# A change to a kernel

A Trainium2 kernel in raw Bass. Each change is traced through the code before it is run; then its result is given, and at the end why.

## The inputs

From the reference program:

~~~python
kernel_name = 'mk_decoder_preln_d1_seqx_r4_a8ff14'
~~~

The reference program's inputs, by name, type and shape:

~~~text
x: float32 [8, 512, 256]
ctx_1024: float32 [8, 512, 256]
L0_attn_Wqkv: float32 [256, 768]
L0_attn_bqkv: float32 [768]
L0_attn_Wln: float32 [256, 256]
L0_attn_bln: float32 [256]
L0_xattn_Wq: float32 [1024, 256]
L0_xattn_bq: float32 [1024]
L0_xattn_Wk: float32 [1024, 256]
L0_xattn_bk: float32 [1024]
L0_xattn_Wv: float32 [1024, 256]
L0_xattn_bv: float32 [1024]
L0_xattn_Wo: float32 [256, 1024]
L0_xattn_bo: float32 [256]
L0_ffn_router_w: float32 [256, 16]
L0_ffn_router_b: float32 [16]
L0_ffn_w1: float32 [16, 256, 512]
L0_ffn_b1: float32 [16, 512]
L0_ffn_w2: float32 [16, 512, 256]
L0_ffn_b2: float32 [16, 256]
~~~

## The kernel

This version passes the check below. Parts that the changes do not touch are left out, as marked.

~~~python
from contextlib import ExitStack
import numpy as np
import concourse.bass as bass
from concourse import mybir
F32 = mybir.dt.float32
F32R = mybir.dt.float32r
BF16 = mybir.dt.bfloat16
I32 = mybir.dt.int32
ACT = mybir.ActivationFunctionType
ALU = mybir.AluOpType
AX = mybir.AxisListType
P = 128
B, S, D = 8, 512, 256
N_TILES = S // P
KC = D // P
# ... lines 16 to 23 left out
RT = ROWS // P
# ... lines 25 to 33 left out
ID, GATE = D, D + 1
# ... lines 35 to 38 left out
NY, NT = 3, 5
ADD_STEP = 16 * RT
ADDS_FROM = 16 * N_TILES * TOPK * ((B - 1) // NY)
LN_EPS, EPS_SUM, EPS_NORM = 1e-5, 1e-7, 1e-12
# ... lines 43 to 53 left out
    def of(self, event):
        assert self.order[self.given] == event, (self.sem, self.order[self.given], event)
        self.given += 1
        return self.sem
class Waits:
    def __init__(self, engine):
        self.engine, self.passed = engine, {}
    def wait_ge(self, signal, event, when=True):
        if when and self.passed.get(id(signal), 0) < signal.value[event]:
            self.engine.wait_ge(signal.sem, signal.value[event])
            self.passed[id(signal)] = signal.value[event]
class Phase:
    def __init__(self, nc, stack, sems, name):
        self.nc, self.stack, self.sems, self.name = nc, stack, sems, name
    def sb(self, name, shape, dtype=F32):
        return self.stack.enter_context(self.nc.sbuf_tensor(f"{self.name}_{name}", shape, dtype))
    def bank(self, name):
# ... lines 71 to 79 left out
        sb = lambda name, shape, dtype=F32: stack.enter_context(nc.sbuf_tensor(f"ahead_{name}", shape, dtype))
# ... lines 81 to 83 left out
        self.bqT, self.bkT, self.bvT = (sb(name, [P, PAIRS]) for name in ("bqT", "bkT", "bvT"))
# ... lines 85 to 94 left out
        sb = lambda name, shape, dtype=F32: stack.enter_context(nc.sbuf_tensor(f"kept_{name}", shape, dtype))
        self.xn3 = sb("xn3", [P, N_TILES, PAY])
        self.rows_i = [sb(f"rows{i}", [P, N_TILES, TOPK], I32) for i in range(2)]
        self.x_in = [sb(f"x{i}", [P, RT, PAY]) for i in range(2)]
# ... lines 99 to 103 left out
class Tables:
# ... lines 105 to 113 left out
    def count_tiles(self, dve, w, done, part, kept, count):
        one, tiles, cum = (self.scr[:, i, :] for i in range(3))
        mult, add, sub = ALU.mult, ALU.add, ALU.subtract
# ... lines 117 to 130 left out
        for at, (first, n) in LATE_W2:
# ... lines 132 to 141 left out
    def find_owners(self, dve, w, done, part, number, kept):
        one, tiles, cum, hit = (self.scr[:, i, :] for i in range(4))
        owner, before, row, some, meets_1, meets_2, used = (self.of_tile[:, i:i + 1] for i in range(7))
        mult, add, sub = ALU.mult, ALU.add, ALU.subtract
# ... lines 146 to 151 left out
        dve.tensor_reduce(before, tiles, AX.X, add).then_inc(done.of("before"), 1)
# ... lines 153 to 162 left out
    def find_rows(self, dve, w, done, part, number, kept, count, ahead=None):
        cum = self.scr[:, 2, :]
        owner, before, row, some, meets_1, meets_2, used = (self.of_tile[:, i:i + 1] for i in range(7))
        mult, add, sub = ALU.mult, ALU.add, ALU.subtract
# ... lines 167 to 201 left out
            dve.tensor_tensor(kept.used[:, 1:E], cum[:, 1:E], cum[:, 0:E - 1], op=sub).then_inc(done.of("part"), 1)
# ... lines 203 to 207 left out
    def give_out(self, dve, done, part, bank, ahead, routing):
# ... lines 209 to 211 left out
        for back in (1, 2):
            skip = back if part == 0 else 0
            dve.tensor_tensor(routing["landed"][back - 1][:, first + skip:first + n], bank[0:1, (1 + back) * P + skip:(1 + back) * P + n],
                              ahead.landed_before[:, first + skip - back:first + n - back], op=ALU.add
                              ).then_inc(done.of(("landed", back)), 1)
def split3(a, b):
    (ah, al), (bh, bl) = a, b
    return ((al, bh), (ah, bl), (ah, bh))
def f32(ap):
    return ap.bitcast(F32)
def row_of(vector, n):
    return vector.rearrange("(a n) -> a n", a=1).broadcast_to([P, n])
def over_tiles(row, tiles):
    return row.rearrange("p (a c) -> p a c", a=1).broadcast_to([P, tiles, row.shape[1]])
def over_columns(ap, n):
    return ap.rearrange("p (t a) -> p t a", a=1).broadcast_to([P, ap.shape[1], n])
def first_attention(nc, sems, d, x1_dram, W, ahead, routing):
    with ExitStack() as stack:
        p = Phase(nc, stack, sems, "a1")
        sb, signal, landed = p.sb, p.counts, p.landed
        cols = lambda name, n=D: sb(name, [P, N_TILES, n])
        pair = lambda name, shape: tuple(sb(f"{name}_{part}", shape, F32R) for part in ("hi", "lo"))
        x1_both = sb("x1_both", [P, 2, N_TILES * D])
# ... lines 235 to 255 stand in the diff
        sq_q, sq_k, sq4 = [cols(f"sq_q{i}") for i in range(2)], cols("sq_k"), sb("sq4", [P, D])
        s2 = [sb(f"s2_{i}", [P, N_TILES, 2]) for i in range(2)]
        s4, qf = [sb(f"s4_{i}", [P, N_TILES]) for i in range(2)], sb("qf", [P, N_TILES])
        k2, k4, k2s = cols("k2"), cols("k4"), pair("k2s", [P, N_TILES, D])
        knorm, k4_rows = sb("knorm", [P, KC]), sb("k4_rows", [P, 2, D])
        T = [p.bank(f"T{i}") for i in range(2)]
        work = [p.bank(f"work{i}") for i in range(4)]
        KV, NB = p.bank("KV"), p.bank("NB")
        chunks = [(name, c) for name in W for c in range(KC)]
        batches, inputs = list(range(B)), list(range(B + 1))
        halves = [(b, u) for b in batches for u in range(2)]
        tiles = [(b, t) for b in batches for t in range(N_TILES)]
# ... lines 268 to 274 stand in the diff
        const = signal("const", ["zero", "ident"])
        ones_set = signal("ones_set", ["zeros_qk", "ones_qk", "power", "ones", "half"])
# ... lines 277 to 285 stand in the diff
        xT_pe, xT_hi, xT_lo = (signal(n, in_blocks) for n in ("xT_pe", "xT_hi", "xT_lo"))
        work_pe, work_ev = signal("work_pe", turns), signal("work_ev", [key for key in turns if key[0] != "qk"])
        v_hi, v_lo, xb_ev = (signal(n, halves) for n in ("v_hi", "v_lo", "xb_ev"))
        squared = signal("squared", [(b, t, part) for b, t in tiles for part in ("k", "q", "q4")])
        s2_eps, s2_inv, k2_ev = (signal(n, halves) for n in ("s2_eps", "s2_inv", "k2_ev"))
# ... lines 291 to 299 stand in the diff
        chunk_hi, chunk_lo = signal("chunk_hi", range(len(chunks))), signal("chunk_lo", range(len(chunks)))
        x1_back, ctx_in, ctx_hi, ctx_lo = landed("x1_back", [0]), landed("ctx_in", [0]), signal("ctx_hi", [0]), signal("ctx_lo", [0])
        small_in = landed("small_in", ["bqT", "bkT", "bvT", "bo", "rw", "rb"])
# ... lines 303 to 305 left out
        x_of = lambda b: x_in[b % 3] if b < B else ahead.x1_0
        chunk_of = lambda b: b - 1 if 1 <= b <= len(chunks) else None
        def sync(sp):
            w = Waits(sp)
            load = lambda b: sp.dma_start(x_in[b % 3][:], d['x'][b].rearrange("(t p) c -> p t c", p=P)
                                          ).then_inc(x_loaded[b % 3].of(b), 16)
# ... lines 312 to 318 stand in the diff
            load(1)
            w.wait_ge(b2_zero, 0)
            for i, at in enumerate(GATE_AT):
                sp.dma_start(b2[at:at + E], d['b2']).then_inc(b2_in.of(i), 16)
            for name, tile in (("bq", ahead.bqT), ("bk", ahead.bkT), ("bv", ahead.bvT)):
                sp.dma_start(tile[:], d[name].rearrange("(k p) -> p k", p=P), allow_slow_non_contiguous=True
                             ).then_inc(small_in.of(name + "T"), 16)
            sp.dma_start(ahead.bo, row_of(d['bo'], D)).then_inc(small_in.of("bo"), 16)
            sp.dma_start(ahead.rw[:], rows('router_w')).then_inc(small_in.of("rw"), 16)
            sp.dma_start(ahead.rb[:], row_of(d['router_b'], E)).then_inc(small_in.of("rb"), 16)
            for b in range(B + 1):
                k = chunk_of(b)
                if k is not None:
                    name, c = chunks[k]
                    w.wait_ge(w_lo, "wvT")
                    w.wait_ge(chunk_lo, k - 1, k >= 1)
                    sp.dma_start(chunk_in, d[name][c * P:(c + 1) * P, :]).then_inc(chunk_loaded.of(k), 16)
                if b == len(chunks) + 1:
                    w.wait_ge(chunk_lo, len(chunks) - 1)
                    sp.dma_start(ahead.ctx32[:], rows_of_ctx(0)).then_inc(ctx_in.of(0), 16)
# ... lines 339 to 347 left out
        def tensor(pe, project_early):
            w = Waits(pe)
            def turn(key):
                i = turn_at[key]
                before = turns[i - 4] if i >= 4 else None
                if before is not None and before[0] == "qk":
                    w.wait_ge(squared, (*before[1:], "q"))
                elif before is not None:
                    w.wait_ge(work_ev, before)
                return bank_of(key)
            def transpose_x(b):
                w.wait_ge(x_norm, b)
                for c in range(KC):
                    w.wait_ge(sqT_hi, (b - 2, c), b >= 2)
                    w.wait_ge(sqT_lo, (b - 2, c), b >= 2)
                    w.wait_ge(xT_lo, (b - 1, c), b == 1)
                    for t in range(N_TILES):
                        m = pe.transpose(T[c][:, t * P:(t + 1) * P], xn[:, t, c * P:(c + 1) * P], ident[:])
                    m.then_inc(xT_pe.of((b, c)), 1)
            def combine_weights():
                w.wait_ge(w_lo, "wvT")
                for c in range(KC):
                    for k in range(KC):
                        for i, (a, ww) in enumerate(split3(WvT, Wln)):
                            m = pe.matmul(KV[:, c * D:(c + 1) * D], a[:, k, c * P:(c + 1) * P], ww[:, k, :],
                                          start=(k == 0 and i == 0), stop=(k == KC - 1 and i == 2))
                m.then_inc(vl_pe.of("weight"), 1)
                w.wait_ge(w_lo, "bvB")
                for k in range(KC):
                    for i, (a, ww) in enumerate(split3(bvB, Wln)):
# ... lines 378 to 411 stand in the diff
                        w.wait_ge(xT_hi, (b, c))
                        w.wait_ge(xT_lo, (b, c))
                        for t in range(N_TILES):
                            m = pe.transpose(T[c][:, t * P:(t + 1) * P], sq_q[done % 2][:, t, c * P:(c + 1) * P], ident[:])
                        m.then_inc(sqT_pe.of((done, c)), 1)
# ... lines 417 to 464 stand in the diff
                    w.wait_ge(kvl_hi, (done, KC - 1))
                    w.wait_ge(kvl_lo, (done, KC - 1))
                    for u in range(2):
                        bank = turn(("y", done, u))
                        for t in (2 * u, 2 * u + 1):
                            for c in range(KC):
                                for i, (a, ww) in enumerate(split3(sqT, kvl)):
                                    m = pe.matmul(bank[:, (t % 2) * D:(t % 2 + 1) * D], a[:, c, t * P:(t + 1) * P],
                                                  ww[:, c, :], start=(c == 0 and i == 0),
                                                  stop=(c == KC - 1 and i == 2))
                        m.then_inc(work_pe.of(("y", done, u)), 1)
# ... lines 476 to 482 stand in the diff
            def square(b, u):
                w.wait_ge(sqT_pe, (b - 2, KC - 1), b >= 2)
                w.wait_ge(qf_ev, b - 2, b >= 2)
                w.wait_ge(k2_ev, (b - 1, u), b >= 1)
                for t in (2 * u, 2 * u + 1):
                    w.wait_ge(work_pe, ("qk", b, t))
                    act.activation(sq_k[:, t, :], bank_of(("qk", b, t))[:, D:512], ACT.Square, accum_out=s2[b % 2][:, t, 1:2]
                                   ).then_inc(squared.of((b, t, "k")), 1)
                    act.activation(sq_q[b % 2][:, t, :], bank_of(("qk", b, t))[:, 0:D], ACT.Square, accum_out=s2[b % 2][:, t, 0:1]
                                   ).then_inc(squared.of((b, t, "q")), 1)
                    w.wait_ge(squared, (b, t, "q"))
                    act.activation(sq4[:], sq_q[b % 2][:, t, :], ACT.Square, accum_out=s4[b % 2][:, t:t + 1]
# ... lines 495 to 503 stand in the diff
                w.wait_ge(kv_pe, b - 1, b >= 1)
                act.activation(k2s[0][:, ts, :], k2[:, ts, :], ACT.Copy).then_inc(k2_hi.of((b, u)), 1)
            def fourth(b, u):
                ts = slice(2 * u, 2 * u + 2)
# ... lines 508 to 514 stand in the diff
            act.activation(warm[:], power[:], ACT.Identity)
            w.wait_ge(wqkv_in, "in")
            w.wait_ge(w_mean_of, "neg")
# ... lines 518 to 525 stand in the diff
            act.activation(WvT[0][:], wvT32, ACT.Copy).then_inc(w_hi.of("wvT"), 1)
            w.wait_ge(bvT_in, "in")
            act.activation(bvB[0], over_columns(bvT[:], P), ACT.Copy).then_inc(w_hi.of("bvB"), 1)
            transpose_x(0)
            for b in range(B + 1):
# ... lines 531 to 537 stand in the diff
                    split_v(b, 0)
                if done >= 0:
                    w.wait_ge(work_pe, ("y", done - 1, 1) if done >= 1 else None, done >= 1)
# ... lines 541 to 549 stand in the diff
                if k is not None:
                    name, c = chunks[k]
                    w.wait_ge(chunk_loaded, k)
                    w.wait_ge(chunk_scaled, k, name == "WqT")
                    act.activation(W[name][0][:, c, :], chunk_in, ACT.Copy).then_inc(chunk_hi.of(k), 1)
                if b == len(chunks) + 1:
                    w.wait_ge(ctx_in, 0)
                    act.activation(ahead.cT0[0][:], ahead.ctx32[:], ACT.Copy).then_inc(ctx_hi.of(0), 1)
                if b < B:
# ... lines 559 to 568 stand in the diff
                if b < B:
                    split_v(b, 1)
                    split_k(b, 1)
                    fourth(b, 1)
        def vector(dve):
            w = Waits(dve)
            sub, add, mult = ALU.subtract, ALU.add, ALU.mult
# ... lines 576 to 587 left out
            def normalise(b):
                w.wait_ge(x_rstd, b)
                w.wait_ge(xT_pe, (b - 1, KC - 1), b >= 1)
                for t in range(N_TILES):
# ... lines 592 to 609 stand in the diff
                w.wait_ge(squared, (b, 2 * u + 1, "q4"))
                dve.tensor_scalar(inv[:, ts, :], inv[:, ts, :], EPS_SUM, None, add).then_inc(s2_eps.of((b, u)), 1)
                w.wait_ge(s2_eps, (b, u))
                dve.reciprocal(inv[:, ts, :], inv[:, ts, :]).then_inc(s2_inv.of((b, u)), 1)
# ... lines 614 to 620 left out
            def add_fourth(b):
                w.wait_ge(k4_ev, (b, 1))
                w.wait_ge(nb_pe, b - 1, b >= 1)
                dve.tensor_tensor(k4_rows[:], k4[:, 0:2, :], k4[:, 2:4, :], op=add).then_inc(k4_sum.of(b), 1)
            def split_k(b, u):
                ts = slice(2 * u, 2 * u + 2)
                w.wait_ge(kv_pe, b - 1, b >= 1)
                w.wait_ge(k2_hi, (b, u))
                dve.tensor_tensor(k2s[1][:, ts, :], k2[:, ts, :], f32(k2s[0][:, ts, :]), op=sub).then_inc(k2_lo.of((b, u)), 1)
# ... lines 630 to 667 left out
            def center_bias():
                hi_row, lo_row = slice(0, 1), slice(HD // 2, HD // 2 + 1)
                w.wait_ge(bqkv_in, "in")
                dve.tensor_reduce(b_mean[:], bias[:, 0:512].rearrange("p (j n) -> p j n", j=2), AX.X, add
                                  ).then_inc(b_mean_of.of("sum"), 1)
                w.wait_ge(b_mean_of, "sum")
                dve.tensor_scalar(b_mean[:], b_mean[:], -1.0 / D, None, mult).then_inc(b_mean_of.of("neg"), 1)
                w.wait_ge(b_mean_of, "neg")
                for j in range(2):
                    i = dve.tensor_scalar(bias[:, j * D:(j + 1) * D], bias[:, j * D:(j + 1) * D], b_mean[:, j:j + 1], None, add)
                i.then_inc(b_mean_of.of("centered"), 1)
                w.wait_ge(b_mean_of, "centered")
                w.wait_ge(ones_set, "ones_qk")
                dve.tensor_copy(bias_qk[hi_row, :], bias[hi_row, 0:512]).then_inc(b_mean_of.of("hi"), 1)
                dve.tensor_copy(bias_qk[lo_row, :], bias[lo_row, 0:512]).then_inc(b_mean_of.of("again"), 1)
                w.wait_ge(b_mean_of, "again")
                dve.tensor_tensor(bias_qk[lo_row, :], bias[lo_row, 0:512], f32(bias_qk[lo_row, :]), op=sub
                                  ).then_inc(b_mean_of.of("lo"), 1)
                dve.tensor_copy(ones_r[:], ones_qk[:]).then_inc(b_mean_of.of("ones"), 1)
            center_bias()
            find_mean(0)
            w.wait_ge(wqkv_in, "in")
            dve.tensor_reduce(w_mean[:], stage[:, :, 0:512].rearrange("p k (j n) -> p k j n", j=2), AX.X, add
                              ).then_inc(w_mean_of.of("sum"), 1)
            w.wait_ge(w_mean_of, "sum")
# ... lines 693 to 706 stand in the diff
            w.wait_ge(w_hi, "wvT")
            dve.tensor_tensor(WvT[1][:], wvT32, f32(WvT[0][:]), op=sub).then_inc(w_lo.of("wvT"), 1)
            w.wait_ge(w_hi, "bvB")
            dve.tensor_tensor(bvB[1], over_columns(bvT[:], P), f32(bvB[0]), op=sub).then_inc(w_lo.of("bvB"), 1)
            find_mean(1)
            for b in range(B + 1):
                done = b - 1
                if done >= 0:
                    add_fourth(done)
# ... lines 716 to 729 stand in the diff
                    get_b2_ready()
                if b == 2:
# ... lines 732 to 736 left out
                if done >= 0:
                    w.wait_ge(work_pe, ("y", done - 1, 1) if done >= 1 else None, done >= 1)
                    for c in range(KC):
                        w.wait_ge(sqT_hi, (done, c))
                        dve.tensor_tensor(sqT[1][:, c, :], T[c][:], f32(sqT[0][:, c, :]), op=sub).then_inc(sqT_lo.of((done, c)), 1)
                if b < B:
# ... lines 743 to 752 stand in the diff
                    w.wait_ge(nb_pe, done)
                    w.wait_ge(kvl_hi, (done - 1, KC - 1), done >= 1)
                    dve.tensor_scalar(knorm[:], NB[:, 0:4].rearrange("p (c j) -> p c j", j=2)[:, :, 0], EPS_NORM ** 2, None, ALU.max
# ... lines 756 to 771 stand in the diff
                    take_y(done, 0)
# ... lines 773 to 776 left out
        def gpsimd(pool):
# ... lines 778 to 781 left out
            def add_x(b, u):
# ... lines 783 to 794 stand in the diff
                               pattern=[[-1, P]], channel_multiplier=1).then_inc(const.of("ident"), 1)
            pool.memset(f32(bias_qk[:]), 0.0).then_inc(ones_set.of("zeros_qk"), 1)
            pool.memset(ones_qk[:], 1.0).then_inc(ones_set.of("ones_qk"), 1)
            pool.memset(power[:], -0.5).then_inc(ones_set.of("power"), 1)
            pool.memset(ones[:], 1.0).then_inc(ones_set.of("ones"), 1)
# ... lines 800 to 820 left out
                pool.memset(ahead.sentinel[:, :, i_:i_ + 1], float(-1 - i_))
# ... lines 822 to 827 stand in the diff
                    add_x(b, 0)
                if 1 <= b < B:
                    find_mean(b + 1)
                if done >= 0:
                    w.wait_ge(kn_max, done)
                    pool.tensor_tensor(knorm[:], knorm[:], power[:, 0:KC], op=ALU.pow).then_inc(kn_inv.of(done), 1)
                k = chunk_of(b)
                if k is not None:
# ... lines 836 to 838 left out
                    pool.tensor_tensor(lo, chunk_in, f32(hi), op=ALU.subtract).then_inc(chunk_lo.of(k), 1)
                if b == len(chunks) + 1:
                    w.wait_ge(ctx_hi, 0)
                    pool.tensor_tensor(ahead.cT0[1][:], ahead.ctx32[:], f32(ahead.cT0[0][:]), op=ALU.subtract).then_inc(ctx_lo.of(0), 1)
                if b == B:
                    w.wait_ge(x_norm, B)
                    w.wait_ge(small_in, "rb")
                    pool.tensor_tensor(ahead.x1_0[:], ahead.x1_0[:], over_tiles(ahead.bo, N_TILES), op=ALU.add).then_inc(bo_added.of(0), 1)
                if b < B:
# ... lines 848 to 853 stand in the diff
ROWS_OF = {3: (3,), 2: (2,), 1: (1, 0)}
PROB_AT = {3: 0, 2: 512, 1: 896, 0: 1152}
# ... lines 856 to 859 left out
TURNS = (((0, (0,)),), ((0, (1, 3)),), ((1, (0,)),), ((1, (1, 3)),), ((0, (2,)), (1, (2,))))
# ... lines 861 to 864 left out
OF_LOAD = {e_: i for i, (first, last) in enumerate(LOAD_W2) for e_ in range(first, last)}
# ... lines 866 to 880 left out
def attention_plan():
    plan = [("begin", None), ("project_k", 0), ("project_v", (0, 0)), ("project_q", 0), ("project_v", (0, 1))]
    high_w2, low_w2 = ((lambda *mine, step=step: [(step, e_) for e_ in mine]) for step in ("high_w2", "low_w2"))
    for n in range(B * PAIRS + 1):
        b, p = divmod(n, PAIRS)
        done, coming = b - 1, b + 1
        turns = [("turn", (n - 1, i)) for i in range(len(TURNS))] if n >= 1 else []
# ... lines 888 to 939 left out
        for step, at in steps:
# ... lines 941 to 946 left out
def cross_attention(nc, sems, spent, d, x1_dram, x1_stored, out, rows_dram, routing, W, projecting, ahead, kept, hold, plan):
    with ExitStack() as stack:
        p = Phase(nc, stack, sems, "xa")
        sb, signal, landed = p.sb, p.counts, p.landed
# ... lines 951 to 953 left out
        cols = lambda n: sb(n, [P, N_TILES, D])
        ident, xn, ctx32, power = ahead.ident, ahead.xn, ahead.ctx32, ahead.power
        bqT, bkT, bvT, bo, rw, rb = ahead.bqT, ahead.bkT, ahead.bvT, ahead.bo, ahead.rw, ahead.rb
# ... lines 957 to 964 left out
        xT = ahead.xT0
# ... lines 966 to 982 left out
        own = lambda name, shape, dtype=F32: heads.enter_context(nc.sbuf_tensor(f"xa_{name}", shape, dtype))
# ... lines 984 to 998 left out
        batches = list(range(B))
        coming = batches[1:]
        blocks, coming_blocks = ([(b, c) for b in bs for c in range(KC)] for bs in (batches, coming))
# ... lines 1002 to 1006 left out
        turns = [(n, i) for n in pairs for i in range(len(TURNS))]
# ... lines 1008 to 1044 left out
        bank_of, turn = {}, 0
        freed_by, alone_after, last_alone = [], {}, (s_exp, (B * PAIRS - 1, 1, 1))
        for step, at in plan:
# ... lines 1048 to 1057 left out
        def bank(step, at):
# ... lines 1059 to 1061 left out
        def sync(sp, w, step, at):
# ... lines 1063 to 1074 left out
            elif step == "fill":
                part, e_ = at
# ... lines 1077 to 1079 left out
                rows = rows_dram[first:last, :].rearrange("(n p a) c -> p n a c", p=P, a=RT)
# ... lines 1081 to 1096 left out
        def tensor(pe, w, step, at):
# ... lines 1098 to 1164 left out
            elif step == "turn":
                n, turn = at
# ... lines 1167 to 1176 left out
            elif step == "weigh":
                pair = at
# ... lines 1179 to 1249 left out
        def scalar(act, w, step, at):
# ... lines 1251 to 1276 left out
            elif step == "soften":
# ... lines 1278 to 1282 left out
                for odd in range(2):
                    for i in ROWS_OF[blk]:
                        col, width = SCORE_COL[i], (i + 1) * P
                        m = act.activation(prob[n % 2][:, odd, PROB_AT[i]:PROB_AT[i] + width],
                                           SB[slot[at]][:, odd, col:col + width], ACT.Exp,
                                           bias=nmax[n % 2][:, i, odd:odd + 1], accum_out=sums[n % 2][:, i, odd:odd + 1])
                    m.then_inc(s_exp.of((n, blk, odd)), 1)
            elif step == "turn":
                n, turn = at
# ... lines 1292 to 1351 left out
        def vector(dve, w, step, at):
# ... lines 1353 to 1411 left out
            elif step == "even":
# ... lines 1413 to 1417 left out
                for odd in range(2):
                    for i in ROWS_OF[blk]:
                        part = prob[n % 2][:, odd, PROB_AT[i]:PROB_AT[i] + (i + 1) * P]
                        m = dve.tensor_scalar(part, part, sums[n % 2][:, i, odd:odd + 1], None, ALU.mult)
                m.then_inc(s_norm.of(at), 1)
            elif step == "output":
                b, g, u = at
                ts, x = slice(2 * u, 2 * u + 2), x1[b % 2]
# ... lines 1426 to 1460 left out
                dve.tensor_reduce(red[:], pr, AX.X, ALU.add).then_inc(r_dve.of((b, "sum")), 1)
# ... lines 1462 to 1493 left out
                dve.tensor_tensor(gate, pr, over_columns(red[:], E), op=ALU.mult).then_inc(r_dve.of((b, "weight")), 1)
# ... lines 1495 to 1512 left out
            elif step == "add_b2":
                b, u = at
                ts = slice(2 * u, 2 * u + 2)
# ... lines 1516 to 1553 left out
        def gpsimd(pool, w, step, at):
# ... lines 1555 to 1586 left out
            elif step == "scatter":
                b, part, n, blk = at
# ... lines 1589 to 1601 left out
CHAIN_AT, CHAIN_END = 6, 15
LATE_ROOM = 552
def experts(nc, sems, d, rows_dram, out, routing, held, ahead, kept, gone):
    with ExitStack() as stack:
        p = Phase(nc, stack, sems, "ex")
        sb, signal, landed = p.sb, p.counts, p.landed
# ... lines 1608 to 1621 left out
        x_in = [*kept.x_in, *(xn3[:].rearrange("p (i a) c -> p i a c", a=RT)[:, i] for i in range(2))]
        w1, xT = [w1_of(0), w1_1], [xT_of(0), xT1]
        y.append(y_of(2))
        XB = [p.bank(f"X{i}") for i in range(2)]
        HB = [p.bank(f"H{i}") for i in range(4)]
# ... lines 1627 to 1643 left out
        bank_of = {j: 0 if CHAIN_AT <= j < CHAIN_END else j % 2 for j in tiles}
# ... lines 1645 to 1675 left out
        def tensor(pe, w, step, j):
# ... lines 1677 to 1693 left out
            elif step == "hidden":
# ... lines 1695 to 1702 left out
                for u in range(FC // 2):
                    bank = HB[2 * (j % 2) + u]
# ... lines 1705 to 1726 left out
        def scalar(act, w, step, j):
# ... lines 1728 to 1747 left out
            elif step == "results":
# ... lines 1749 to 1752 left out
                for a in range(RT):
                    w.wait_ge(y_pe, (j, a))
                    act.activation(y[j % NY][:, a, :], YB[a][:, 0:D], ACT.Copy,
                                   scale=tail[j % NT][:, a, bass.ds(own + GATE - D, 1)]).then_inc(y_ev.of((j, a)), 1)
# ... lines 1757 to 1820 left out
    sb = lambda n, shape, dt=F32: stack.enter_context(nc.sbuf_tensor("routing_" + n, shape, dt))
# ... lines 1822 to 1824 left out
def decoder_layer(nc, d, out):
    with ExitStack() as stack:
# ... lines 1827 to 1832 left out
        cT0, xT0 = (tuple(projecting.enter_context(nc.sbuf_tensor(f"ahead_{name}_{part}", [P, KC, S], F32R, side="right"))
# ... lines 1834 to 1837 left out
        first = early.enter_context(nc.semaphore("first"))
# ... lines 1839 to 1915 left out
~~~

## The check

Each version is built for the chip and then run in the instruction-level simulator with its race detector on. The run must end, and the outputs must be finite and agree with the reference within bounds. A version can fail by a data race, a semaphore race, a deadlock, NaN or inf, wrong values, a read of memory that it has not written, or a refusal by the build. The simulator fills memory that was never written with NaN and refuses most reads of bytes that still belong to an earlier tile.

## Change 1, to the kernel above

~~~diff
--- before.py
+++ after.py
@@ -235,21 +235,21 @@
         ident, power, xn = ahead.ident, ahead.power, ahead.xn
         chunk_in = ahead.ctx32[:].rearrange("p k s -> p (k s)")
         wln32, wvT32 = (chunk_in[:, i * KC * D:(i + 1) * KC * D].rearrange("p (k n) -> p k n", k=KC) for i in range(2))
-        Wall = pair("wall", [P, KC, 2 * 512])
-        Wln, kvT, kvl = (pair(name, [P, KC, D]) for name in ("wln", "kvT", "kvl"))
-        WvT, bvB = kvT, tuple(part[:, :, 0:P] for part in kvl)
-        bias, bvT, bln = sb("bias", [P, 2 * 512]), sb("bvT", [P, KC]), sb("bln", [P, D])
+        Wall = pair("wall", [P, KC, 3 * D])
+        Wln, WvT, kvl = (pair(name, [P, KC, D]) for name in ("wln", "wvT", "kvl"))
+        bvB = tuple(part[:, :, 0:P] for part in kvl)
+        bias, bvT, bln, bvl = sb("bias", [P, 512]), sb("bvT", [P, KC]), sb("bln", [P, D]), sb("bvl", [P, D])
         w_mean, b_mean = sb("w_mean", [P, KC, 2]), sb("b_mean", [P, 2])
         x_in = [cols(f"x{i}") for i in range(3)]
         x1 = [x1_both[:, i, :].rearrange("p (t c) -> p t c", c=D) for i in range(2)]
-        stage = x1_both[:].rearrange("p i n -> p (i n)")[:, 0:KC * 768].rearrange("p (k n) -> p k n", k=KC)
+        stage = x1_both[:].rearrange("p i n -> p (i n)")[:, 0:KC * 512].rearrange("p (k n) -> p k n", k=KC)
         stats, mv = sb("ln_stats", [P, N_TILES, 6]), sb("ln_mv", [P, N_TILES, 2])
         rstd = sb("ln_rstd", [P, N_TILES])
         ones, half = sb("ones", [P, 2]), sb("half", [P, N_TILES])
         identb, maskb = sb("identb", [P, P], BF16), sb("maskb", [P, P], BF16)
         b2, b2_hi = sb("b2", [P, D]), sb("b2_hi", [P, D], F32R)
         warm = sb("warm", [P, N_TILES])
-        vv, bias_qk, ones_r = cols("vv", 512), sb("bias_qk", [P, 512], F32R), sb("ones_r", [P, P], F32R)
+        vl, bias_qk, ones_r = cols("vl"), sb("bias_qk", [P, 512], F32R), sb("ones_r", [P, P], F32R)
         ones_qk = sb("ones_qk", [P, P])
         xT, sqT = ahead.xT0, pair("sqT", [P, KC, S])
         v = [pair(f"v{i}", [P, N_TILES, D]) for i in range(2)]
@@ -268,7 +268,7 @@
         blocks, in_blocks = ([(b, c) for b in bs for c in range(KC)] for bs in (batches, inputs))
         turns = []
         for b in range(B + 1):
-            turns += [(kind, b, t) for u in range(2) for kind in ("qk", "vv") for t in (2 * u, 2 * u + 1)] if b < B else []
+            turns += [at for u in range(2) for at in (("qk", b, 2 * u), ("qk", b, 2 * u + 1), ("vl", b, u))] if b < B else []
             turns += [("y", b - 1, u) for u in range(2)] if b >= 1 else []
         turn_at = {key: i + 2 * (key[:2] == ("y", B - 1)) for i, key in enumerate(turns)}
         bank_of = lambda key: work[turn_at[key] % 4]
@@ -277,9 +277,9 @@
         wqkv_in, wln_in, wvT_in = (landed(n, ["in"]) for n in ("wqkv_in", "wln_in", "wvT_in"))
         bqkv_in, bvT_in, bln_in = (landed(n, ["in"]) for n in ("bqkv_in", "bvT_in", "bln_in"))
         w_mean_of, b_mean_of = signal("w_mean_of", ["sum", "neg"]), signal("b_mean_of", ["sum", "neg", "centered", "hi", "again", "lo", "ones"])
-        w_hi, w_lo = signal("w_hi", ["qkv", "wln", "wvT", "bvB"]), signal("w_lo", ["qkv", "wln", "wvT", "bvB"])
+        w_hi, w_lo = signal("w_hi", ["qk", "wln", "wvT", "bvB"]), signal("w_lo", ["qk", "wln", "wvT", "bvB"])
         vl_pe, vl_hi, vl_lo = (signal(n, ["weight"]) for n in ("vl_pe", "vl_hi", "vl_lo"))
-        vl_bias = signal("vl_bias", ["product", "sum"])
+        vl_bias = signal("vl_bias", ["product", "taken"])
         x_loaded = [landed(f"x_loaded{i}", batches[i::3]) for i in range(3)]
         x_stats, x_mv, x_var = (signal(n, inputs) for n in ("x_stats", "x_mv", "x_var"))
         x_rstd, x_norm = signal("x_rstd", inputs), signal("x_norm", inputs)
@@ -291,9 +291,9 @@
         k2_hi, k2_lo, k4_ev = (signal(n, halves) for n in ("k2_hi", "k2_lo", "k4_ev"))
         s4_root, s4_a, s4_b, s4_c, qf_ev = (signal(n, batches) for n in ("s4_root", "s4_a", "s4_b", "s4_c", "qf_ev"))
         sqT_pe, sqT_hi, sqT_lo = (signal(n, blocks) for n in ("sqT_pe", "sqT_hi", "sqT_lo"))
-        kv_pe, kv_hi, kv_lo, nb_pe = (signal(n, batches) for n in ("kv_pe", "kv_hi", "kv_lo", "nb_pe"))
+        kv_pe, nb_pe, x_biased = (signal(n, batches) for n in ("kv_pe", "nb_pe", "x_biased"))
         k4_sum, kn_max, kn_inv = signal("k4_sum", batches), signal("kn_max", batches), signal("kn_inv", batches)
-        kvl_pe, kvl_hi, kvl_lo = (signal(n, blocks) for n in ("kvl_pe", "kvl_hi", "kvl_lo"))
+        kvl_hi, kvl_lo = signal("kvl_hi", blocks), signal("kvl_lo", blocks)
         x1_stored = [landed(f"x1_stored{i}", batches[i::2]) for i in range(2)]
         chunk_loaded = landed("chunk_loaded", range(len(chunks)))
         chunk_scaled = signal("chunk_scaled", [i for i, (name, _) in enumerate(chunks) if name == "WqT"])
@@ -312,7 +312,7 @@
             rows = lambda name: d[name].rearrange("(k p) n -> p k n", p=P)
             rows_of_ctx = lambda b: d['ctxT'][b].rearrange("(k p) s -> p k s", p=P)
             load(0)
-            sp.dma_start(stage[:], rows('Wqkv')).then_inc(wqkv_in.of("in"), 16)
+            sp.dma_start(stage[:], d['Wqkv'][:, 0:512].rearrange("(k p) n -> p k n", p=P)).then_inc(wqkv_in.of("in"), 16)
             sp.dma_start(wln32[:], rows('Wln')).then_inc(wln_in.of("in"), 16)
             sp.dma_start(wvT32[:], rows('WvT1')).then_inc(wvT_in.of("in"), 16)
             sp.dma_start(bln[:], row_of(d['bln'], D)).then_inc(bln_in.of("in"), 16)
@@ -378,34 +378,37 @@
                         m = pe.matmul(NB[:, 0:D], a[:, k, :], ww[:, k, :], start=(k == 0 and i == 0),
                                       stop=(k == KC - 1 and i == 2))
                 m.then_inc(vl_bias.of("product"), 1)
-            def project(b, kind, *ts):
+            def project_qk(b, *ts):
                 w.wait_ge(xT_hi, (b, KC - 1))
                 w.wait_ge(xT_lo, (b, KC - 1))
-                w.wait_ge(w_lo, "qkv")
-                if kind == "vv":
-                    w.wait_ge(vl_hi, "weight")
-                    w.wait_ge(vl_lo, "weight")
-                at = slice(0, 512) if kind == "qk" else slice(512, 1024)
+                w.wait_ge(w_lo, "qk")
                 for t in ts:
-                    bank = turn((kind, b, t))
+                    bank = turn(("qk", b, t))
                     for c in range(KC):
                         for i, (a, ww) in enumerate(split3(xT, Wall)):
-                            m = pe.matmul(bank[:], a[:, c, t * P:(t + 1) * P], ww[:, c, at],
-                                          start=(c == 0 and i == 0), stop=(kind == "vv" and c == KC - 1 and i == 2))
-                    if kind == "qk":
-                        w.wait_ge(b_mean_of, "ones")
-                        m = pe.matmul(bank[:], ones_r[:], bias_qk[:], start=False, stop=True)
-                    m.then_inc(work_pe.of((kind, b, t)), 1)
+                            pe.matmul(bank[:], a[:, c, t * P:(t + 1) * P], ww[:, c, 0:512], start=(c == 0 and i == 0), stop=False)
+                    w.wait_ge(b_mean_of, "ones")
+                    pe.matmul(bank[:], ones_r[:], bias_qk[:], start=False, stop=True).then_inc(work_pe.of(("qk", b, t)), 1)
+            def project_vl(b, u):
+                w.wait_ge(vl_hi, "weight")
+                w.wait_ge(vl_lo, "weight")
+                bank = turn(("vl", b, u))
+                for t in (2 * u, 2 * u + 1):
+                    for c in range(KC):
+                        for i, (a, ww) in enumerate(split3(xT, Wall)):
+                            m = pe.matmul(bank[:, (t % 2) * D:(t % 2 + 1) * D], a[:, c, t * P:(t + 1) * P], ww[:, c, 512:768],
+                                          start=(c == 0 and i == 0), stop=(c == KC - 1 and i == 2))
+                m.then_inc(work_pe.of(("vl", b, u)), 1)
             w.wait_ge(const, "ident")
             transpose_x(0)
             for b in range(B + 1):
                 done = b - 1
                 if b < B:
-                    project(b, "qk", 0, 1)
+                    project_qk(b, 0, 1)
                 if b == 0:
                     combine_weights()
                 if b < B:
-                    project(b, "vv", 0, 1)
+                    project_vl(b, 0)
                 if done >= 0:
                     for c in range(KC):
                         w.wait_ge(squared, (done, N_TILES - 1, "q4"))
@@ -417,48 +420,35 @@
                     if b == B:
                         w.wait_ge(chunk_lo, len(chunks) - 1)
                         w.wait_ge(ctx_lo, 0)
-                        w.wait_ge(work_ev, ("vv", B - 1, 2))
+                        w.wait_ge(squared, (B - 1, N_TILES - 1, "q"))
                         project_early("project_k", 0)
                     w.wait_ge(k2_hi, (done, 1))
                     w.wait_ge(k2_lo, (done, 1))
                     w.wait_ge(v_hi, (done, 1))
                     w.wait_ge(v_lo, (done, 1))
-                    w.wait_ge(vl_hi, "weight")
                     w.wait_ge(kvl_hi, (done - 1, KC - 1), done >= 1)
                     w.wait_ge(kvl_lo, (done - 1, KC - 1), done >= 1)
                     for c in range(KC):
                         for t in range(N_TILES):
-                            for i, (a, ww) in enumerate(split3(v[done % 2], k2s)):
+                            for i, (a, ww) in enumerate(split3(k2s, v[done % 2])):
                                 m = pe.matmul(KV[:, c * D:(c + 1) * D], a[:, t, c * P:(c + 1) * P], ww[:, t, :],
                                               start=(t == 0 and i == 0), stop=(t == N_TILES - 1 and i == 2))
                     m.then_inc(kv_pe.of(done), 1)
                     w.wait_ge(k4_sum, done)
                     w.wait_ge(ones_set, "ones")
-                    w.wait_ge(vl_bias, "sum")
+                    w.wait_ge(vl_bias, "taken")
                     w.wait_ge(kn_max, done - 1, done >= 1)
                     for c in range(KC):
                         for t in range(2):
                             m = pe.matmul(NB[:, 2 * c:2 * c + 2], k4_rows[:, t, c * P:(c + 1) * P], ones[:], start=(t == 0), stop=(t == 1))
                     m.then_inc(nb_pe.of(done), 1)
                 if b < B:
-                    project(b, "qk", 2, 3)
-                    project(b, "vv", 2)
+                    project_qk(b, 2, 3)
+                    project_vl(b, 1)
+                    transpose_x(b + 1)
                 else:
-                    w.wait_ge(work_ev, ("vv", B - 1, 3))
+                    w.wait_ge(work_ev, ("vl", B - 1, 1))
                     project_early("project_v", (0, 0))
-                if done >= 0:
-                    w.wait_ge(kv_hi, done)
-                    w.wait_ge(kv_lo, done)
-                    w.wait_ge(kn_max, done)
-                    for c in range(KC):
-                        for k in range(KC):
-                            for i, (a, ww) in enumerate(split3(kvT, Wln)):
-                                m = pe.matmul((KV, NB)[c][:, 0:D], a[:, k, c * P:(c + 1) * P], ww[:, k, :],
-                                              start=(k == 0 and i == 0), stop=(k == KC - 1 and i == 2))
-                        m.then_inc(kvl_pe.of((done, c)), 1)
-                if b < B:
-                    project(b, "vv", 3)
-                    transpose_x(b + 1)
                 if done >= 0:
                     w.wait_ge(sqT_hi, (done, KC - 1))
                     w.wait_ge(sqT_lo, (done, KC - 1))
@@ -476,7 +466,7 @@
         def scalar(act):
             w = Waits(act)
             def transpose_x(b):
-                w.wait_ge(work_pe, ("vv", b - 1, N_TILES - 1) if b >= 1 else None, b >= 1)
+                w.wait_ge(work_pe, ("vl", b - 1, 1) if b >= 1 else None, b >= 1)
                 for c in range(KC):
                     w.wait_ge(xT_pe, (b, c))
                     act.activation(xT[0][:, c, :], T[c][:], ACT.Copy).then_inc(xT_hi.of((b, c)), 1)
@@ -495,9 +485,9 @@
                                    ).then_inc(squared.of((b, t, "q4")), 1)
             def split_v(b, u):
                 ts = slice(2 * u, 2 * u + 2)
-                w.wait_ge(work_ev, ("vv", b, 2 * u + 1))
+                w.wait_ge(work_ev, ("vl", b, u))
                 w.wait_ge(kv_pe, b - 2, b >= 2)
-                act.activation(v[b % 2][0][:, ts, :], vv[:, ts, 0:D], ACT.Copy).then_inc(v_hi.of((b, u)), 1)
+                act.activation(v[b % 2][0][:, ts, :], vl[:, ts, :], ACT.Copy).then_inc(v_hi.of((b, u)), 1)
             def split_k(b, u):
                 ts = slice(2 * u, 2 * u + 2)
                 w.wait_ge(k2_ev, (b, u))
@@ -508,7 +498,7 @@
                 w.wait_ge(k2_ev, (b, u))
                 w.wait_ge(k4_sum, b - 1, b >= 1)
                 act.activation(k4[:, ts, :], k2[:, ts, :], ACT.Square).then_inc(k4_ev.of((b, u)), 1)
-            act.dma_start(bias[:, 0:768], row_of(d['bqkv'], 768)).then_inc(bqkv_in.of("in"), 16)
+            act.dma_start(bias[:], row_of(d['bqkv'][0:512], 512)).then_inc(bqkv_in.of("in"), 16)
             act.dma_start(bvT[:], d['bqkv'][512:768].rearrange("(k p) -> p k", p=P),
                           allow_slow_non_contiguous=True).then_inc(bvT_in.of("in"), 16)
             w.wait_ge(ones_set, "power")
@@ -518,8 +508,8 @@
             for c in range(KC):
                 for j in range(2):
                     js = slice(j * D, (j + 1) * D)
-                    act.activation(Wall[0][:, c, js], stage[:, c, js], ACT.Identity, bias=w_mean[:, c, j:j + 1])
-            act.activation(Wall[0][:, :, 512:768], stage[:, :, 512:768], ACT.Copy).then_inc(w_hi.of("qkv"), 1)
+                    i = act.activation(Wall[0][:, c, js], stage[:, c, js], ACT.Identity, bias=w_mean[:, c, j:j + 1])
+            i.then_inc(w_hi.of("qk"), 1)
             w.wait_ge(wln_in, "in")
             act.activation(Wln[0][:], wln32, ACT.Copy).then_inc(w_hi.of("wln"), 1)
             w.wait_ge(wvT_in, "in")
@@ -531,7 +521,7 @@
                 done = b - 1
                 if b == 0:
                     w.wait_ge(vl_pe, "weight")
-                    act.activation(Wall[0][:, :, 768:1024], KV[:].rearrange("p (k n) -> p k n", k=KC), ACT.Copy
+                    act.activation(Wall[0][:, :, 512:768], KV[:].rearrange("p (k n) -> p k n", k=KC), ACT.Copy
                                    ).then_inc(vl_hi.of("weight"), 1)
                 if b < B:
                     square(b, 0)
@@ -541,9 +531,6 @@
                     for c in range(KC):
                         w.wait_ge(sqT_pe, (done, c))
                         act.activation(sqT[0][:, c, :], T[c][:], ACT.Copy).then_inc(sqT_hi.of((done, c)), 1)
-                    w.wait_ge(kv_pe, done)
-                    act.activation(kvT[0][:], KV[:].rearrange("p (k n) -> p k n", k=KC), ACT.Copy
-                                   ).then_inc(kv_hi.of(done), 1)
                 if b < B:
                     split_k(b, 0)
                 k = chunk_of(b)
@@ -559,10 +546,11 @@
                     fourth(b, 0)
                     square(b, 1)
                 if done >= 0:
+                    w.wait_ge(kv_pe, done)
                     w.wait_ge(kn_inv, done)
+                    w.wait_ge(work_pe, ("y", done - 1, 1) if done >= 1 else None, done >= 1)
                     for c in range(KC):
-                        w.wait_ge(kvl_pe, (done, c))
-                        act.activation(kvl[0][:, c, :], (KV, NB)[c][:, 0:D], ACT.Copy, scale=knorm[:, c:c + 1]
+                        act.activation(kvl[0][:, c, :], KV[:, c * D:(c + 1) * D], ACT.Copy, scale=knorm[:, c:c + 1]
                                        ).then_inc(kvl_hi.of((done, c)), 1)
                 if b < B:
                     transpose_x(b + 1)
@@ -592,18 +580,18 @@
                     i = dve.tensor_scalar(xn[:, t, :], x_of(b)[:, t, :], mv[:, t, 0:1], rstd[:, t:t + 1], sub, mult)
                 i.then_inc(x_norm.of(b), 1)
             def transpose_x(b):
-                w.wait_ge(work_pe, ("vv", b - 1, N_TILES - 1) if b >= 1 else None, b >= 1)
+                w.wait_ge(work_pe, ("vl", b - 1, 1) if b >= 1 else None, b >= 1)
                 for c in range(KC):
                     w.wait_ge(xT_hi, (b, c))
                     dve.tensor_tensor(xT[1][:, c, :], T[c][:], f32(xT[0][:, c, :]), op=sub).then_inc(xT_lo.of((b, c)), 1)
-            def take_vv(b, t):
-                w.wait_ge(vl_bias, "sum")
-                w.wait_ge(v_hi, (b - 1, t // 2), b >= 1)
-                w.wait_ge(v_lo, (b - 1, t // 2), b >= 1)
-                w.wait_ge(xb_ev, (b - 1, t // 2), b >= 1)
-                w.wait_ge(work_pe, ("vv", b, t))
-                dve.tensor_tensor(vv[:, t, :], bank_of(("vv", b, t))[:], bias[:, 512:1024], op=add
-                                  ).then_inc(work_ev.of(("vv", b, t)), 1)
+            def take_vl(b, u):
+                w.wait_ge(vl_bias, "taken")
+                w.wait_ge(v_hi, (b - 1, u), b >= 1)
+                w.wait_ge(v_lo, (b - 1, u), b >= 1)
+                w.wait_ge(xb_ev, (b - 1, u), b >= 1)
+                w.wait_ge(work_pe, ("vl", b, u))
+                dve.tensor_tensor(vl[:, 2 * u:2 * u + 2, :], bank_of(("vl", b, u))[:].rearrange("p (t c) -> p t c", c=D),
+                                  over_tiles(bvl, 2), op=add).then_inc(work_ev.of(("vl", b, u)), 1)
             def scale_k(b, u):
                 ts = slice(2 * u, 2 * u + 2)
                 inv = s2[b % 2]
@@ -693,14 +681,13 @@
             dve.tensor_scalar(w_mean[:], w_mean[:], -1.0 / D, None, mult).then_inc(w_mean_of.of("neg"), 1)
             normalise(0)
             w.wait_ge(w_mean_of, "neg")
-            w.wait_ge(w_hi, "qkv")
+            w.wait_ge(w_hi, "qk")
             for c in range(KC):
                 for j in range(2):
                     js = slice(j * D, (j + 1) * D)
-                    dve.scalar_tensor_tensor(Wall[1][:, c, js], stage[:, c, js], w_mean[:, c, j:j + 1],
+                    i = dve.scalar_tensor_tensor(Wall[1][:, c, js], stage[:, c, js], w_mean[:, c, j:j + 1],
                                              f32(Wall[0][:, c, js]), op0=add, op1=sub)
-            dve.tensor_tensor(Wall[1][:, :, 512:768], stage[:, :, 512:768], f32(Wall[0][:, :, 512:768]), op=sub
-                              ).then_inc(w_lo.of("qkv"), 1)
+            i.then_inc(w_lo.of("qk"), 1)
             transpose_x(0)
             w.wait_ge(w_hi, "wln")
             dve.tensor_tensor(Wln[1][:], wln32, f32(Wln[0][:]), op=sub).then_inc(w_lo.of("wln"), 1)
@@ -716,14 +703,12 @@
                 if b < B:
                     if b == 0:
                         w.wait_ge(vl_hi, "weight")
-                        dve.tensor_tensor(Wall[1][:, :, 768:1024], KV[:].rearrange("p (k n) -> p k n", k=KC),
-                                          f32(Wall[0][:, :, 768:1024]), op=sub).then_inc(vl_lo.of("weight"), 1)
-                        w.wait_ge(bln_in, "in")
+                        dve.tensor_tensor(Wall[1][:, :, 512:768], KV[:].rearrange("p (k n) -> p k n", k=KC),
+                                          f32(Wall[0][:, :, 512:768]), op=sub).then_inc(vl_lo.of("weight"), 1)
                         w.wait_ge(vl_bias, "product")
-                        dve.tensor_tensor(bias[:, 768:1024], NB[:, 0:D], bln[:], op=add).then_inc(vl_bias.of("sum"), 1)
+                        dve.tensor_copy(bvl[:], NB[:, 0:D]).then_inc(vl_bias.of("taken"), 1)
                         normalise(1)
-                    for t in range(2):
-                        take_vv(b, t)
+                    take_vl(b, 0)
                 if 1 <= b < B:
                     find_mean(b + 1)
                 if b == 1:
@@ -743,10 +728,6 @@
                     scale_k(b, 0)
                 if 1 <= b < B:
                     normalise(b + 1)
-                if done >= 0:
-                    w.wait_ge(kv_hi, done)
-                    dve.tensor_tensor(kvT[1][:], KV[:].rearrange("p (k n) -> p k n", k=KC), f32(kvT[0][:]), op=sub
-                                      ).then_inc(kv_lo.of(done), 1)
                 if b < B:
                     split_k(b, 0)
                 if done >= 0:
@@ -756,16 +737,14 @@
                                       ).then_inc(kn_max.of(done), 1)
                 if done >= 0:
                     weigh_q(done)
-                if b < B:
-                    take_vv(b, 2)
                 if done >= 0:
                     w.wait_ge(kn_inv, done)
                     for c in range(KC):
                         w.wait_ge(kvl_hi, (done, c))
-                        dve.scalar_tensor_tensor(kvl[1][:, c, :], (KV, NB)[c][:, 0:D], knorm[:, c:c + 1],
+                        dve.scalar_tensor_tensor(kvl[1][:, c, :], KV[:, c * D:(c + 1) * D], knorm[:, c:c + 1],
                                                  f32(kvl[0][:, c, :]), op0=mult, op1=sub).then_inc(kvl_lo.of((done, c)), 1)
                 if b < B:
-                    take_vv(b, 3)
+                    take_vl(b, 1)
                     transpose_x(b + 1)
                     scale_k(b, 1)
                 if done >= 0:
@@ -783,12 +762,17 @@
                 ts = slice(2 * u, 2 * u + 2)
                 w.wait_ge(v_hi, (b, u))
                 w.wait_ge(kv_pe, b - 2, b >= 2)
-                pool.tensor_tensor(v[b % 2][1][:, ts, :], vv[:, ts, 0:D], f32(v[b % 2][0][:, ts, :]), op=ALU.subtract
+                pool.tensor_tensor(v[b % 2][1][:, ts, :], vl[:, ts, :], f32(v[b % 2][0][:, ts, :]), op=ALU.subtract
                                    ).then_inc(v_lo.of((b, u)), 1)
+                w.wait_ge(x_biased, b)
+                pool.tensor_tensor(x_in[b % 3][:, ts, :], vl[:, ts, :], x_in[b % 3][:, ts, :], op=ALU.add
+                                   ).then_inc(xb_ev.of((b, u)), 1)
+            def add_bln(b):
+                w.wait_ge(bln_in, "in")
                 w.wait_ge(x_loaded[b % 3], b)
                 w.wait_ge(x_norm, b)
-                pool.tensor_tensor(x_in[b % 3][:, ts, :], vv[:, ts, D:512], x_in[b % 3][:, ts, :], op=ALU.add
-                                   ).then_inc(xb_ev.of((b, u)), 1)
+                pool.tensor_tensor(x_in[b % 3][:], x_in[b % 3][:], over_tiles(bln, N_TILES), op=ALU.add
+                                   ).then_inc(x_biased.of(b), 1)
             pool.memset(ident[:], 0.0).then_inc(const.of("zero"), 1)
             w.wait_ge(const, "zero")
             pool.affine_select(out=ident[:], in_=ident[:], compare_op=ALU.not_equal, fill=1.0, base=0,
@@ -822,6 +806,7 @@
             pool.memset(routing["count"][:], 0.0)
             pool.iota(ahead.landed_before[:].rearrange("a (n y) -> a n y", y=NY), [[ADD_STEP, -(-MOE_TILES // NY)], [0, NY]], base=ADDS_FROM,
                       channel_multiplier=0, allow_small_or_imprecise_dtypes=True)
+            add_bln(0)
             for b in range(B + 1):
                 done = b - 1
                 if b < B:
@@ -848,6 +833,8 @@
                     w.wait_ge(squared, (b, N_TILES - 1, "q4"))
                     pool.tensor_tensor(s4[b % 2][:], s4[b % 2][:], half[:], op=ALU.pow).then_inc(s4_root.of(b), 1)
                     add_x(b, 1)
+                if b + 1 < B:
+                    add_bln(b + 1)
         engines = {"tensor": tensor, "scalar": scalar, "vector": vector, "gpsimd": gpsimd, "sync": sync}
         return engines, x1_stored, {"work_ev": work_ev, "bo_added": bo_added}
 BLOCKS = (3, 2, 1)
~~~

### Trace

1. Hunks in order.
- Buffers: `Wall` becomes 768 wide; `WvT` gets its own pair; `kvT` goes; `bias` is 512 wide; `bvl` is new; `stage` is 2×512; `vv` becomes `vl` [P,4,256].
- `turns`: per half, two "qk" turns and one "vl" turn; rotation over `work[0..3]`.
- Signals: "qkv" becomes "qk", "sum" becomes "taken"; `kv_hi`, `kv_lo`, `kvl_pe` go; `x_biased` is new.
- sync: loads 512 columns of Wqkv.
- tensor: `project_qk`, `project_vl`; KV operands swapped; early waits changed; the second product into `(KV, NB)[c]` removed.
- scalar: waits renamed; `split_v` reads `vl`; shorter bias load; "qk" increment moved; `Wall[..., 512:768]` from KV; `kvT` copy removed; `kvl[0]` read from `KV[:, c*D:(c+1)*D]`.
- vector: `take_vl`; `bvl` copied from NB; `kvT` low part removed; `kvl[1]` read from the same KV slices.
- gpsimd: `add_x` reads `vl`; `add_bln` new, called before the loop and at the end of each trip with `b + 1 < B`.

2. Arithmetic. Before: `kvl = knorm·(k2ᵀ v) Wln` with `v = xn Wv + bv`, and x gained `v Wln + bln`. After: `vl = xn (Wv Wln) + bv Wln = v Wln`. With `k2s` stationary, KV block c is k2ᵀ vl with k columns c·128 onward on the partitions, which `knorm[:, c:c+1]` scales. x gains `bln`, then `vl`. The two forms agree.

3. Space per partition. `Wall` −4096 B, `bias` −2048, `bvl` +1024, `vl` −4096; `WvT` replaces `kvT` at equal size. The total falls.

4. Bank rotation. Batch 0 holds turns 0–5: qk0, qk1, vl0, qk2, qk3, vl1 on banks 0,1,2,3,0,1. Batch b≥1 starts at 6+8(b−1): banks 2,3,0,1,2,3, then y(b−1) on 0,1. Batch 1: turn 6 (qk(1,0), bank 2) waits `work_ev` of turn 2, vl(0,0). Batch 4: vl(4,0) is turn 32 and waits turn 28, y(2,0). Last: y(7,u) are list places 62, 63, shifted to 64, 65, banks 0,1; they wait `turns[60]`, `turns[61]`, which are y(6,u) on banks 0,1. Each turn waits for the reader of the previous tenant. Event order vl0, vl1, y0, y1 matches `take_vl(b,0)`, `take_vl(b,1)`, `take_y(done,0)`, so the assert in `of` holds for the printed calls.

5. Early projections at b=8. The old waits freed turn 74 (bank 2) and turn 75 (bank 3). The last tenants are now qk(7,3), turn 58, bank 2, freed by `squared (7,3,"q")`, and vl(7,1), turn 59, bank 3, freed by `work_ev ("vl",7,1)`. Same banks, same order. The body of `project_early` is left out.

6. Two groups in one "vl" bank. t=2u runs six matmuls into columns 0:256 and ends; t=2u+1 then starts on 256:512. The Trainium skill, "PSUM — Partial Sum Buffer", states that a starting matmul clears bits and not data, and that matmuls complete in program order. The first sum is finished before its bits are cleared. KV's two c groups run the same way, one after the other.

7. First writers. `Wall[..., 512:768]`: scalar (`vl_hi`) and vector (`vl_lo`), both awaited in `project_vl`. `bvl`: written after `vl_bias "product"`, and `take_vl` waits "taken". `vl`: written in `take_vl` after `v_hi`, `v_lo`, `xb_ev` of (b−1,u); scalar reads after `work_ev`, gpsimd after `v_hi`. `bias[:, 0:512]` is fully loaded. `xT` is rewritten only after `work_pe ("vl", b-1, 1)`, its last reader. `over_tiles(bvl, 2)` and `over_tiles(bln, N_TILES)` rearrange a whole tensor to [P,1,256] and broadcast; one PSUM input on vector, SBUF only on gpsimd. No gap in these.

8. Removed waits. `vl_hi "weight"` before the KV write at done=0 is covered: `project_vl(0,0)` waited both `vl_hi` and `vl_lo`. `kv_hi`/`kv_lo` guarded `kvT`, now gone. `kn_max done` guarded the NB overwrite; NB's next write still waits `kn_max, done - 1`, and "taken" at done=0. The old `kvl_pe` also placed the `kvl` write behind y(done−1); scalar now has `work_pe ("y", done-1, 1)` and vector has that wait at the top of its `sqT` block. At done=0 `kvl` overwrites `bvB` after `kv_pe 0`, later on TensorE than the bias product. The next KV write waits `kvl_hi` and `kvl_lo` of (done−1, 1). All covered.

9. `add_bln`. It waits `bln_in`, `x_loaded`, `x_norm b`, so normalise has read `x_in` first; `add_x` waits `x_biased b`. Can `add_bln(0)` block on its own engine? `x_norm 0` needs `x_rstd 0`. The gpsimd loop calls `find_mean` only from batch 2 on; the calls for 0 and 1 are not printed. For b≥1, `add_bln(b+1)` at the end of trip b needs `normalise(b+1)`, which needs `x_rstd (b+1)` from earlier in that trip. Scalar's `kn_inv done` wait needs `kn_max`, `nb_pe` and `k4_sum` of done, all upstream of it. The printed lines form no cycle.

10. The `kvl` evacuation. `KV[:]` holds 2×256 fp32, one 2 KiB bank on 128 partitions. Scalar issues, with no wait between them:
`act.activation(kvl[0][:, c, :], KV[:, c * D:(c + 1) * D], ...)` for c=0 and c=1, incrementing `kvl_hi (done, c)`.
Vector does `w.wait_ge(kvl_hi, (done, c))` and then reads `KV[:, c * D:(c + 1) * D]`.
done=0: `kvl_hi` reaches 1 after scalar's c=0. Vector may then read KV[:, 0:256] while scalar reads KV[:, 256:512]. done=3: value 7 releases it; done=7: value 15. Does anything hold vector's c=0 read until scalar's c=1 ends? None of the printed earlier waits, `kn_inv done`, `nb_pe done` and `kvl_hi (done-1, 1)` among them, implies `kvl_hi (done, 1)`. The body of `weigh_q` is left out. Scalar's c=1 in turn waits on nothing from vector. Before the change c=1 lived in NB, so the overlapping pair touched two banks. The same skill page states that two engines on one bank and quadrant collide, a ScalarE read against a VectorE read included, even at disjoint columns. The pair is unordered in every batch, first at done=0.

11. Other two-reader banks. The weight copy reads all of KV on scalar and vector follows `vl_hi`. `T[c]` reads are one bank per c, low after high. NB is read by vector alone now. These stay ordered.

12. Weighing. Values, rotation, first writes and removed waits close. One fault stands: scalar's read of KV[:, 256:512] and vector's read of KV[:, 0:256] share a bank with no semaphore between them, and that lack of order exists on every schedule. No printed line gives a refusal or hang ahead of it. The remaining doubt is whether the detector reports a read against a read in one bank. The forecast is a PSUM bank conflict at trip b=1.

Verdict before the run: it fails with a data race (chance of passing: 20 in 100).

### Result

The version failed with a data race.

~~~text
PsumBankConflict: PSUM bank conflict (core 0): DVE READ(a1_KV) and the earlier Activation READ(a1_KV) both use PSUM bank 6, partitions 0-31, and nothing orders them: the earlier instruction is Activation instruction #53 and engine DVE is only synchronized with Activation instructions through #52.
Prior Instruction I-17472 : ACT Activation out=[dt.float32r@a1_kvl_hi_set+256:[[512, 128], [1, 256]]] in=[dt.float32@a1_KV_set+256:[[512, 128], [1, 256]], 0, dt.float32@a1_knorm_set+1:[[2, 128], [1, 1]], 0] func=ActivationFunctionType.Copy  update:S[a1_kvl_hi]++1
Current Instruction I-23540 : DVE TensorScalarPtr wait:S[a1_kvl_hi]>=1 out=[dt.float32r@a1_kvl_lo_set:[[512, 128], [1, 256]]] in=[dt.float32@a1_KV_set:[[512, 128], [1, 256]], dt.float32@a1_knorm_set:[[2, 128], [1, 1]], dt.float32@a1_kvl_hi_set:[[512, 128], [1, 256]]] op0=AluOpType.mult reverse0=False op1=AluOpType.subtract reverse1=False apply_transpose=False is_tensor_scalar_addr=False is_scalar_tensor_tensor=True is_tensor_tensor_scan=False negate_second_output=False  update:S[a1_kvl_lo]++1
~~~

## Trying a fix

Step 10 found this: ACT #53 reads `KV` from +256 with `knorm` +1, so c=1, and raises `kvl_hi`; DVE waits only for 1, reached by c=0 (#52), then reads +0 in bank 6. DVE must wait for `(done, KC - 1)`.

~~~diff
--- before.py
+++ after.py
@@ -741,5 +741,5 @@
                     w.wait_ge(kn_inv, done)
                     for c in range(KC):
-                        w.wait_ge(kvl_hi, (done, c))
+                        w.wait_ge(kvl_hi, (done, KC - 1))
                         dve.scalar_tensor_tensor(kvl[1][:, c, :], KV[:, c * D:(c + 1) * D], knorm[:, c:c + 1],
                                                  f32(kvl[0][:, c, :]), op0=mult, op1=sub).then_inc(kvl_lo.of((done, c)), 1)
~~~

At done=0 the wait becomes 2, at done=7 it becomes 16, so both ScalarE reads of `KV` end before VectorE's first. TensorE's next `KV` write already waits for `kvl_hi` and `kvl_lo` of `KC - 1`. No cycle appears: ScalarE's c=1 needs nothing from VectorE after this wait. No count or space changes. The remaining risk is a fault later than the first report, in the `vl` turns, `add_bln` or the early projections at b=8. Chance of passing: 86 in 100.

The patched version passed the check.

The run confirms that VectorE's wait for `(done, KC - 1)` clears the report and that no later fault follows in the simulator; the patched version was not run on a chip. The patch cures the fault: both ScalarE reads of `KV` end before VectorE's first. It gives up only the overlap of VectorE's c=0 read with ScalarE's c=1 read, which one bank does not allow. The same wait could stand once above the loop.

## Why change 1 failed

The deciding rule is in the Trainium skill, "PSUM — Partial Sum Buffer": two engines may not use one bank and quadrant at once, read against read and disjoint columns included. Before the change `(KV, NB)[c][:, 0:D]` protected the per-c wait: the pair that could overlap read two banks, and vector's c=1 read of NB waited for scalar's c=1.

By that page a chip is harmed when the reads overlap: status 1004 and mostly wrong read data (not run).

The trace in hindsight. Step 10 decided it before the run: it named the bank, the two reads and the first trip at which they meet. Its values 7 and 15 recount as 2·done+1, and the turn numbers of steps 4 and 5 recount correctly.

The result settles two doubts: the detector does report read against read in one bank, and the left-out `weigh_q` holds no wait that orders the pair. No refusal or hang came first. Step 5 rested on the unseen `project_early`, step 9 on the unprinted work behind `x_rstd` for batches 0 and 1. The patched version leaves those lines alone and passes, which is a simulator pass only.

To carry over. When a change moves slices that two of TensorE, ScalarE and VectorE access under a per-slice semaphore from separate PSUM banks into one bank, check whether one engine's access to any slice can overlap the other's access to another slice; reads against reads and disjoint columns of one bank and quadrant still collide.
